# Node MLP residual layers: bias, ReLU and skip connection split between the Scalar and Vector engines, with a shifted node schedule

A Trainium2 kernel in raw Bass, reviewed for correctness before it was run.

## The reference

~~~python
import numpy as np
import jax
import jax.numpy as jnp
def _softmax(x, axis=-1):
    return jax.nn.softmax(x, axis=axis)
def _gelu(x):
    return jax.nn.gelu(x, approximate=True)
def _silu(x):
    return jax.nn.silu(x)
def _sigmoid(x):
    return jax.nn.sigmoid(x)
def _layernorm(x, axis=-1, eps=1e-05):
    m = jnp.mean(x, axis=axis, keepdims=True)
    v = jnp.var(x, axis=axis, keepdims=True)
    return (x - m) / jnp.sqrt(v + eps)
def _scatter_add(tgt, idx, src, axis=0):
    return tgt.at[idx].add(src)
def _segment_sum(src, seg, n):
    return jax.ops.segment_sum(src, seg, n)
kernel_name = 'mk_gnn_resnorm_d2_gnn_r8_ce1a88'
def setup_inputs(seed: int=0):
    np.random.seed(seed)
    _w = jnp.asarray
    def _rec_inputs():
        import jax
        import jax.numpy as jnp
        _gk = jax.random.key(seed)
        x = -0.0003713 + 1 * jax.random.normal(jax.random.fold_in(_gk, 1), (6250, 256), jnp.float32)
        _s = jax.random.randint(jax.random.fold_in(_gk, 2), (100000,), 0, 6250, jnp.int32)
        _d = jax.random.randint(jax.random.fold_in(_gk, 3), (100000,), 0, 6250, jnp.int32)
        _loop = jnp.arange(6250, dtype=jnp.int32)
        src = jnp.concatenate([_s, _d, _loop])
        dst = jnp.concatenate([_d, _s, _loop])
        _o = jnp.argsort(dst, stable=True)
        src = src[_o]
        dst = dst[_o]
        edge_attr_128 = -0.000128692 + 0.999872 * jax.random.normal(jax.random.fold_in(_gk, 12), (206250, 128), jnp.float32)
        edge_attr_64 = -5.3897e-05 + 0.999841 * jax.random.normal(jax.random.fold_in(_gk, 13), (206250, 64), jnp.float32)
        return (x, src, dst, edge_attr_128, edge_attr_64)
    x, src, dst, edge_attr_128, edge_attr_64 = _rec_inputs()
    def _L0_gnn_setup():
        import jax, jax.numpy as jnp
        import numpy as np
        N_NODES = 6250
        N_EDGES = 50000
        D_NODE = 256
        D_EDGE = 64
        LN_EPS = 1e-06
        def _layer_norm(x, scale, bias):
            mu = jnp.mean(x, axis=-1, keepdims=True)
            var = jnp.mean(jnp.square(x - mu), axis=-1, keepdims=True)
            return (x - mu) * jax.lax.rsqrt(var + LN_EPS) * scale + bias
        def _glorot(key, shape):
            fan_in, fan_out = shape
            std = jnp.sqrt(2.0 / (fan_in + fan_out))
            return std * jax.random.normal(key, shape, dtype=jnp.float32)
        def _relu_mlp_skip(x, Ws, bs):
            n = len(Ws)
            for i, (W, b) in enumerate(zip(Ws, bs)):
                y = x @ W + b
                if i < n - 1:
                    y = jax.nn.relu(y)
                x = x + y if y.shape[-1] == x.shape[-1] else y
            return x
        key = jax.random.key(seed)
        ks = jax.random.split(key, 10)
        inp = {'nodes': jax.random.normal(ks[0], (N_NODES, D_NODE), dtype=jnp.float32), 'edges': jax.random.normal(ks[1], (N_EDGES, D_EDGE), dtype=jnp.float32), 'senders': jax.random.randint(ks[2], (N_EDGES,), 0, N_NODES, dtype=jnp.int32), 'receivers': jax.random.randint(ks[3], (N_EDGES,), 0, N_NODES, dtype=jnp.int32), 'W_message': _glorot(ks[4], (D_NODE + D_EDGE, D_NODE)), 'mlp_W0': _glorot(ks[5], (D_NODE, D_NODE)), 'mlp_b0': jnp.zeros((D_NODE,), jnp.float32), 'mlp_W1': _glorot(ks[6], (D_NODE, D_NODE)), 'mlp_b1': jnp.zeros((D_NODE,), jnp.float32), 'mlp_W2': _glorot(ks[7], (D_NODE, D_NODE)), 'mlp_b2': jnp.zeros((D_NODE,), jnp.float32), 'ln_aggr_scale': jnp.ones((D_NODE,), jnp.float32), 'ln_aggr_bias': jnp.zeros((D_NODE,), jnp.float32), 'ln_out_scale': jnp.ones((D_NODE,), jnp.float32), 'ln_out_bias': jnp.zeros((D_NODE,), jnp.float32)}
        return inp
    _L0_gnn_all = _L0_gnn_setup()
    _L0_gnn_in = {k: v for k, v in _L0_gnn_all.items() if k in ('W_message', 'mlp_W0', 'mlp_b0', 'mlp_W1', 'mlp_b1', 'mlp_W2', 'mlp_b2', 'ln_aggr_scale', 'ln_aggr_bias', 'ln_out_scale', 'ln_out_bias')}
    del _L0_gnn_all
    def _L1_gnn_setup():
        import jax, jax.numpy as jnp
        import numpy as np
        SLOPE = 0.2
        N_NODES = 1250
        N_EDGES = 40000
        D_NODE = 256
        D_EDGE = 128
        D_HID = 256
        key = jax.random.key(seed)
        ks = jax.random.split(key, 10)
        node_features = jax.random.normal(ks[0], (N_NODES, D_NODE), dtype=jnp.float32)
        edge_features = jax.random.normal(ks[1], (N_EDGES, D_EDGE), dtype=jnp.float32)
        edge_index = jax.random.randint(ks[2], (2, N_EDGES), 0, N_NODES, dtype=jnp.int64)
        def lin(k, fan_in, fan_out):
            lim = 1.0 / np.sqrt(fan_in)
            kw, kb = jax.random.split(k)
            W = jax.random.uniform(kw, (fan_in, fan_out), minval=-lim, maxval=lim, dtype=jnp.float32)
            b = jax.random.uniform(kb, (fan_out,), minval=-lim, maxval=lim, dtype=jnp.float32)
            return (W, b)
        w_W, w_b = lin(ks[3], D_NODE, D_HID)
        ew_W, ew_b = lin(ks[4], D_EDGE, D_HID)
        a_W, a_b = lin(ks[5], 3 * D_HID, 1)
        return {'node_features': node_features, 'edge_features': edge_features, 'edge_index': edge_index, 'w_W': w_W, 'w_b': w_b, 'ew_W': ew_W, 'ew_b': ew_b, 'a_W': a_W, 'a_b': a_b}
    _L1_gnn_all = _L1_gnn_setup()
    _L1_gnn_in = {k: v for k, v in _L1_gnn_all.items() if k in ('w_W', 'w_b', 'ew_W', 'ew_b', 'a_W', 'a_b')}
    del _L1_gnn_all
    return {'x': x, 'src': src, 'dst': dst, 'edge_attr_128': edge_attr_128, 'edge_attr_64': edge_attr_64, 'L0_gnn_W_message': _L0_gnn_in['W_message'], 'L0_gnn_mlp_W0': _L0_gnn_in['mlp_W0'], 'L0_gnn_mlp_b0': _L0_gnn_in['mlp_b0'], 'L0_gnn_mlp_W1': _L0_gnn_in['mlp_W1'], 'L0_gnn_mlp_b1': _L0_gnn_in['mlp_b1'], 'L0_gnn_mlp_W2': _L0_gnn_in['mlp_W2'], 'L0_gnn_mlp_b2': _L0_gnn_in['mlp_b2'], 'L0_gnn_ln_aggr_scale': _L0_gnn_in['ln_aggr_scale'], 'L0_gnn_ln_aggr_bias': _L0_gnn_in['ln_aggr_bias'], 'L0_gnn_ln_out_scale': _L0_gnn_in['ln_out_scale'], 'L0_gnn_ln_out_bias': _L0_gnn_in['ln_out_bias'], 'L1_gnn_w_W': _L1_gnn_in['w_W'], 'L1_gnn_w_b': _L1_gnn_in['w_b'], 'L1_gnn_ew_W': _L1_gnn_in['ew_W'], 'L1_gnn_ew_b': _L1_gnn_in['ew_b'], 'L1_gnn_a_W': _L1_gnn_in['a_W'], 'L1_gnn_a_b': _L1_gnn_in['a_b']}
def reference(x, src, dst, edge_attr_128, edge_attr_64, L0_gnn_W_message, L0_gnn_mlp_W0, L0_gnn_mlp_b0, L0_gnn_mlp_W1, L0_gnn_mlp_b1, L0_gnn_mlp_W2, L0_gnn_mlp_b2, L0_gnn_ln_aggr_scale, L0_gnn_ln_aggr_bias, L0_gnn_ln_out_scale, L0_gnn_ln_out_bias, L1_gnn_w_W, L1_gnn_w_b, L1_gnn_ew_W, L1_gnn_ew_b, L1_gnn_a_W, L1_gnn_a_b):
    import jax
    import jax.numpy as jnp
    def _L0_gnn_ref(nodes, edges, senders, receivers, W_message, mlp_W0, mlp_b0, mlp_W1, mlp_b1, mlp_W2, mlp_b2, ln_aggr_scale, ln_aggr_bias, ln_out_scale, ln_out_bias):
        import jax, jax.numpy as jnp
        import numpy as np
        N_NODES = 6250
        N_EDGES = 50000
        D_NODE = 256
        D_EDGE = 64
        LN_EPS = 1e-06
        def _layer_norm(x, scale, bias):
            mu = jnp.mean(x, axis=-1, keepdims=True)
            var = jnp.mean(jnp.square(x - mu), axis=-1, keepdims=True)
            return (x - mu) * jax.lax.rsqrt(var + LN_EPS) * scale + bias
        def _glorot(key, shape):
            fan_in, fan_out = shape
            std = jnp.sqrt(2.0 / (fan_in + fan_out))
            return std * jax.random.normal(key, shape, dtype=jnp.float32)
        def _relu_mlp_skip(x, Ws, bs):
            n = len(Ws)
            for i, (W, b) in enumerate(zip(Ws, bs)):
                y = x @ W + b
                if i < n - 1:
                    y = jax.nn.relu(y)
                x = x + y if y.shape[-1] == x.shape[-1] else y
            return x
        total_nodes = nodes.shape[0]
        sender_features = nodes[senders]
        msg_in = jnp.concatenate([sender_features, edges], axis=-1)
        messages = msg_in @ W_message
        agg = jax.ops.segment_sum(messages, receivers, num_segments=total_nodes)
        h = _layer_norm(jax.nn.relu(agg) + nodes, ln_aggr_scale, ln_aggr_bias)
        nodes_out = _relu_mlp_skip(h, [mlp_W0, mlp_W1, mlp_W2], [mlp_b0, mlp_b1, mlp_b2])
        nodes_new = _layer_norm(nodes + nodes_out, ln_out_scale, ln_out_bias)
        return nodes_new
    def _L1_gnn_ref(node_features, edge_features, edge_index, w_W, w_b, ew_W, ew_b, a_W, a_b):
        import jax, jax.numpy as jnp
        import numpy as np
        SLOPE = 0.2
        N_NODES = 1250
        N_EDGES = 40000
        D_NODE = 256
        D_EDGE = 128
        D_HID = 256
        N = node_features.shape[0]
        lrelu = lambda x: jax.nn.leaky_relu(x, negative_slope=SLOPE)
        h = lrelu(node_features @ w_W + w_b)
        edge_h = lrelu(edge_features @ ew_W + ew_b)
        tgt = edge_index[0]
        nbr = edge_index[1]
        h_i = h[tgt]
        h_j = h[nbr]
        e_ij = jnp.concatenate([h_i, h_j, edge_h], axis=-1) @ a_W + a_b
        seg_max = jax.ops.segment_max(e_ij, tgt, num_segments=N)
        ex = jnp.exp(e_ij - seg_max[tgt])
        seg_sum = jax.ops.segment_sum(ex, tgt, num_segments=N)
        alpha = ex / seg_sum[tgt]
        msg = alpha * h_j
        out = jax.ops.segment_sum(msg, tgt, num_segments=N)
        return lrelu(out)
    edge_index = jnp.stack([src, dst])
    x = _layernorm(x + _L0_gnn_ref(x, edge_attr_64, src, dst, L0_gnn_W_message, L0_gnn_mlp_W0, L0_gnn_mlp_b0, L0_gnn_mlp_W1, L0_gnn_mlp_b1, L0_gnn_mlp_W2, L0_gnn_mlp_b2, L0_gnn_ln_aggr_scale, L0_gnn_ln_aggr_bias, L0_gnn_ln_out_scale, L0_gnn_ln_out_bias), axis=-1)
    x = _layernorm(x + _L1_gnn_ref(x, edge_attr_128, edge_index, L1_gnn_w_W, L1_gnn_w_b, L1_gnn_ew_W, L1_gnn_ew_b, L1_gnn_a_W, L1_gnn_a_b), axis=-1)
    return x
_drawn_inputs = setup_inputs
def setup_inputs(seed=0):
    import zlib
    import numpy as np
    out = dict(_drawn_inputs(seed))
    spreads = {'L0_gnn_mlp_b0': (0.0, 0.276),
     'L0_gnn_mlp_b1': (0.0, 0.342),
     'L0_gnn_mlp_b2': (0.0, 0.336),
     'L0_gnn_ln_aggr_scale': (1.0, 0.2),
     'L0_gnn_ln_aggr_bias': (0.0, 0.1),
     'L0_gnn_ln_out_scale': (1.0, 0.2),
     'L0_gnn_ln_out_bias': (0.0, 0.1)}
    factors = {'edge_attr_128': 6.929, 'L1_gnn_ew_W': 7.481, 'L1_gnn_ew_b': 37.354, 'L1_gnn_a_W': 5.187}
    for name, (base, spread) in spreads.items():
        noise = np.random.default_rng([zlib.crc32(name.encode()), seed]).standard_normal(out[name].shape)
        drawn = base * np.exp(spread * noise) if base else spread * noise
        out[name] = jnp.asarray(drawn.astype(out[name].dtype))
    for name, factor in factors.items():
        out[name] = (out[name] * factor).astype(out[name].dtype)
    return out
~~~

## The kernel before

This version passed the check below.

Parts that the change does not touch are left out, as marked.

~~~python
from contextlib import ExitStack
import concourse.bass as bass
from concourse import mybir
ALU = mybir.AluOpType
ACT = mybir.ActivationFunctionType
F32 = mybir.dt.float32
BF16 = mybir.dt.bfloat16
I32 = mybir.dt.int32
U32 = mybir.dt.uint32
U16 = mybir.dt.uint16
AX = mybir.AxisListType
P = 128
GC = 7
TURN = 4
L = 16
U = 2
TILES = L * U
EB = 4
SUMS = (5, 5, 5, 4, 4, 4, 4, 4)
HR = 4
SA = sum(SUMS)
NB_SUMS = len(SUMS)
SLOPE = 0.2
LN_EPS = 1e-6
RES_EPS = 1e-5
MASKED = -1e38
WHOLE = 12582912.0
LOWEST = -1e37
# ... lines 29 to 37 left out
def build(nc, a, n_nodes, n_edges):
    z = sizes(n_nodes, n_edges)
    NT, NB, GP, RT, EP, NPM, NCH = (z[n] for n in ("tiles", "blocks", "gp", "rec_tiles", "passes", "most_passes", "chunks"))
    USED, NTA = z["used"], z["sum_tiles"]
    NH = NB + 1
    D = a["x"].shape[1]
    DE0 = a["edge64"].shape[2]
    W0 = D + DE0
    KC = D // P
    HW = D + 2
    NS = NT // L
    NGC = RT // GC
    RC = -(-(RT + P) // P)
    SPAN = RC * P * P
    DUMP = RT * P
    FAR = 4096.0
    DST = 1 << (NB * P - 1).bit_length()
    NBP = NB + NB % 2
    N2 = 2 * NBP
    assert N2 <= P
    nodetab = nc.dram_tensor("nodetab", [NH * P, HW], F32, kind="Internal").ap()
    x1_rows = nc.dram_tensor("x1_rows", [NH * P, D], F32, kind="Internal").ap()
    recs = nc.dram_tensor("recs", [2 * SPAN, 1], F32, kind="Internal").ap()
    with ExitStack() as top:
        def sb(name, shape, dt=F32, ctx=top):
            return ctx.enter_context(nc.sbuf_tensor(name, shape, dt))
        def sem(name, ctx=top):
            return ctx.enter_context(nc.semaphore(name))
# ... lines 66 to 71 left out
        def stage_sem(name):
            return nc.alloc_semaphore(name=name)
        pairs = [top.enter_context(nc.psum_tensor(f"bank{i}", [P, 1024], F32)) for i in range(4)]
# ... lines 75 to 120 left out
        with ExitStack() as ctx:
# ... lines 122 to 187 left out
            PACK = 512 // NB
            PIECES = [(n, c, min(512, NPM - c)) for n in range(2) for c in range(0, NPM, 512)]
# ... lines 190 to 201 left out
            def _(pool):
                nc.gpsimd.iota(iota_i[:], pattern=[[1, P]], base=0, channel_multiplier=0).then_inc(iota_done, 1)
                nc.gpsimd.iota(lane_i[:], pattern=[[1, 1]], base=0, channel_multiplier=1).then_inc(iota_done, 1)
                nc.gpsimd.iota(gnum_i[:], pattern=[[1, GP]], base=0, channel_multiplier=GP).then_inc(iota_done, 1)
                nc.gpsimd.iota(gnum_ci[:], pattern=[[1, max(NGC, NPM)]], base=0, channel_multiplier=0).then_inc(iota_done, 1)
                pool.wait_ge(cand_ready, 1)
                nc.gpsimd.partition_all_reduce(best[:].rearrange("p a b -> p (a b)"), cand[:].rearrange("p a b -> p (a b)"),
                                               P, bass.bass_isa.ReduceOp.max).then_inc(best_ready, 1)
            @block.tensor
            def _(pe):
# ... lines 212 to 235 left out
            def _(dve):
# ... lines 237 to 284 left out
                link(v.tensor_tensor(ge[:], le[:], over_blocks(gmax[:]), ALU.mult))
                link(v.tensor_reduce(cand[:, 1, :], ge[:], AX.X, ALU.max))
                v.memset(lo[:], 0.0).then_inc(cand_ready, 1)
                link(v.tensor_copy(dst_f[:], dst_i[:, 0:NTA]))
# ... lines 289 to 303 left out
                link(v.tensor_tensor(cnt[:, 0:NB], best[:, 0, :], lo[:], ALU.subtract))
                link(v.tensor_scalar(cnt[:, 0:NB], cnt[:, 0:NB], 1.0, None, ALU.max))
                wide = [P, NB, NCH]
                link(v.tensor_tensor(over_j[:], cnt[:, 0:NB].unsqueeze(2).to_broadcast(wide), steps[:].unsqueeze(1).to_broadcast(wide),
# ... lines 308 to 310 left out
                link(v.tensor_copy(last_col[:], cum[:, NB - 1:NB]))
                link(v.tensor_scalar(passes[:], last_col[:], float(EP), None, ALU.max))
                link(v.tensor_tensor(first[:, 0:NB], cum[:, 0:NB], cnt[:, 0:NB], ALU.subtract))
                link(v.memset(begin[:], float(NTA)))
# ... lines 315 to 325 left out
                for j, (n, c, many) in enumerate(PIECES):
                    dve.wait_ge(tables_ready, j + 1)
                    out = block_f[:, c + 1:c + 1 + many] if n == 0 else jumps_p[:, c:c + many]
                    v.tensor_copy(out, banks[4 + j % 4][:, 0:many]).then_inc(tables_kept, 1)
                dve.wait_ge(tables_kept, len(PIECES))
# ... lines 331 to 367 left out
                link(v.tensor_copy(at_all[:, 0:U], dump[:].to_broadcast([P, U])))
                link(v.tensor_reduce(most[:], cnt_bc[:], AX.X, ALU.max))
                link(v.tensor_scalar(most[:], most[:], float(P - 1), None, ALU.add))
                link(v.tensor_copy(q_end[:], most[:]))
                link(v.tensor_scalar(q_end[:], q_end[:], 7, None, ALU.logical_shift_right))
                link(v.tensor_scalar(most[:], q_end[:], 1.0, None, ALU.max))
                link(v.memset(has[:], 0.0))
                link(v.tensor_tensor_scan(q_cum[:], most[:], has[:], 0.0, ALU.add, ALU.add))
# ... lines 376 to 384 left out
                link(v.tensor_scalar(turns_i[:], turns_i[:], TURN.bit_length() - 1, None, ALU.logical_shift_right))
                link(v.tensor_scalar(c_turns[:, 0:1], turns_i[:], 2, None, ALU.max))
                link(v.tensor_scalar(c_turns[:, 1:2], c_turns[:, 0:1], 1, None, ALU.subtract))
                link(v.tensor_copy(c_block[:], banks[2][:, 0:NGC]))
        with ExitStack() as ctx:
# ... lines 390 to 393 left out
            ab_col = sb("ab_col", [P, 1], F32, ctx)
            w_msg = sb("w_msg", [P, KC + 1, D], F32, ctx)
            w_mlp = sb("w_mlp", [P, 3, KC, D], F32, ctx)
            b_mlp = sb("b_mlp", [P, 3, KC], F32, ctx)
            w_node = sb("w_node", [P, KC, D], F32, ctx)
            rows = sb("rows", [P, SA, W0], F32, ctx)
            row["a_edge"], row["ew_b"] = rows[:, 0, 0:D], rows[:, 1, 0:D]
            hot = [sb(f"hot{u}", [P, max(SUMS), P], F32, ctx) for u in range(HR)]
            picked = [sb(f"picked{j}", [P, max(SUMS)], I32, ctx) for j in range(NB_SUMS)]
            rel = sb("rel", [P, SA], F32, ctx)
            base_cur = sb("base_cur", [P, 1], F32, ctx)
# ... lines 405 to 413 left out
            HALF = (NBP + L) // 2
# ... lines 415 to 424 left out
            sorted_bf = sb("sorted_bf", [P, 3, N2], BF16, ctx)
            r_rest = sb("r_rest", [P, TILES], F32, ctx)
            out_rows = [sb(f"out_rows{u}", [P, P], F32, ctx) for u in range(U)]
            at_now = [sb(f"at_now{u}", [P, 1], I32, ctx) for u in range(U)]
            x_blk = sb("x_blk", [P, D], F32, ctx)
            s_cur = sb("s_cur", [P, W0], F32, ctx)
            s_t = sb("s_t", [P, (KC + 1) * P], F32, ctx)
            u_n = sb("u_n", [P, D], F32, ctx)
            u2 = sb("u2", [P, D], F32, ctx)
            stats = sb("stats", [P, 6], F32, ctx)
            mv = sb("mv", [P, 2], F32, ctx)
            rstd = sb("rstd", [P, 1], F32, ctx)
            std = sb("std", [P, 1], F32, ctx)
            eps = [sb(f"eps{n}", [P, 1], F32, ctx) for n in range(3)]
            h_t = sb("h_t", [P, KC, P], F32, ctx)
            y_t = s_t[:, 0:KC * P].rearrange("p (c n) -> p c n", c=KC)
            x1_cur = u_n
            x1_t = h_t
            tab = sb("tab", [P, HW], F32, ctx)
            p_cur = sb("p_cur", [P, 1], F32, ctx)
            w_in = sem("w_in", ctx)
            consts = sem("consts", ctx)
            dve_done = sem("dve_done2", ctx)
            f_in = [sem(f"f_in{k}", ctx) for k in range(2)]
            x_in = [sem(f"x_in{j}", ctx) for j in range(NB_SUMS)]
            e_in = [sem(f"e_in{j}", ctx) for j in range(NB_SUMS)]
            o = {n: sem(n, ctx) for n in (
                "y_ready", "logit_ready", "hb_ready", "tri_ready", "tri_kept", "paired", "looked", "halved", "ranked",
                "slot_ready", "tagged_ready", "sorted", "rows_ready", "at_ready", "summed", "hot_ready",
                "picked_ready", "tot_ready", "base_ready", "rel_ready", "go_ready", "keys_ready", "folded", "packed", "turned", "parts_ready", "seeded", "primed")}
            rows_out = sem("rows_out", ctx)
            nx = {n: sem("n_" + n, ctx) for n in (
                "x", "s", "sps", "st", "agg", "h0", "h0ps", "h0t", "y0", "y1", "y2", "act0", "act1", "act2",
                "res0", "res1", "res2", "back", "x1", "x1ps", "x1t", "hid", "tab", "tab_out", "x1_out", "dve", "p", "var", "std")}
            block = ctx.enter_context(nc.Block())
            TR, ND, YT = banks[7][:, 0:(KC + 1) * P], banks[7][:, 0:D], banks[7][:, D:2 * D]
            TRI = banks[4][:, 0:N2]
            LOGITS = (banks[0], banks[1], banks[2], banks[3], banks[6])
            RING = [b for many in (5, 4, 5, 4, 5, 4, 5) for b in range(many)]
            assert len(RING) == TILES
            SINCE = [next(n for n in range(1, TILES + 1) if RING[(kk - n) % TILES] == RING[kk]) for kk in range(TILES)]
            def logits_of(kk):
                return LOGITS[RING[kk % TILES]][:, 0:D + 2]
            SORT, TURNED, S_PS = banks[4][:, 0:3 * N2], banks[4][0:N2, 3 * N2:3 * N2 + P], banks[5][:, 0:W0]
            assert 3 * N2 + P <= 512
            Y0, LOG0, SUM0 = 2 * EB, max(n - kk for kk, n in enumerate(SINCE)), NB_SUMS
            STARTS = [sum(SUMS[:j]) for j in range(NB_SUMS)]
            BATCH = [j for j, n in enumerate(SUMS) for _ in range(n)]
            FIRST, LAST = 3, 30
            SUM_AT = [FIRST + s * (LAST - FIRST + 1) // SA for s in range(SA)]
            def count_of(eng):
                return eng.value_load(passes[0:1, 0:1], min_val=EP, max_val=NPM - 1)
            def block_at(eng, p):
                return eng.value_load(block_i[:, bass.ds(p, 1)], min_val=0, max_val=NB)
            def tile_at(eng, p):
                return eng.value_load(tile_i[:, bass.ds(p, 1)], min_val=0, max_val=USED)
            def edges_at(eng, p):
                return eng.value_load(edges_i[:, bass.ds(p, 1)], min_val=0, max_val=EP + 1)
            @block.sync
            def _(sp):
# ... lines 485 to 491 left out
                load(ab_col[:], a["a_b"].to_broadcast([P, 1]))
                for c in range(KC):
                    load(w_msg[:, c, :], a["W_message"][c * P:(c + 1) * P, :])
                    load(w_node[:, c, :], a["w_W"][c * P:(c + 1) * P, :])
                    for n in range(3):
                        load(w_mlp[:, n, c, :], a[f"mlp_W{n}"][c * P:(c + 1) * P, :])
                load(w_msg[0:DE0, KC, :], a["W_message"][D:D + DE0, :])
                for n in range(3):
                    load(b_mlp[:, n, :], a[f"mlp_b{n}"])
                def load_x(p):
                    sp.wait_ge(nx["x1"], p)
                    d = block_at(sp, p)
                    sp.dma_start(x_blk[:], a["x"][bass.ds(d * P, P), :]).then_inc(nx["x"], 16)
# ... lines 505 to 516 left out
                load_x(n)
                wait_alone(sp, (nx["tab_out"], n * 16 + 16))
            W_LOADS = 1 + 3 + 6 + 1 + KC * 5 + 1 + 3
            @block.gpsimd
# ... lines 521 to 548 left out
            def _(pe):
# ... lines 550 to 598 left out
                def turn_rows(w, u):
# ... lines 600 to 602 left out
                    ins.then_inc(o["turned"], 1)
                def turn_s(d):
                    pe.wait_ge(nx["s"], d + 1)
                    for c in range(KC):
                        nc.tensor.transpose(TR[:, c * P:(c + 1) * P], s_cur[:, c * P:(c + 1) * P], ident[:])
                    nc.tensor.transpose(TR[0:DE0, KC * P:(KC + 1) * P], s_cur[:, D:W0], ident[:]).then_inc(nx["sps"], 1)
                def messages(d):
                    pe.wait_ge(nx["st"], d + 1)
                    for c in range(KC):
                        mm(ND[:, 0:D], s_t[:, c * P:(c + 1) * P], w_msg[:, c, :], start=(c == 0), stop=False)
                    mm(ND[:, 0:D], s_t[0:DE0, KC * P:(KC + 1) * P], w_msg[0:DE0, KC, :], start=False,
                       stop=True).then_inc(nx["agg"], 1)
                def turn(out, src, done):
                    for c in range(KC):
                        ins = nc.tensor.transpose(out[:, c * P:(c + 1) * P], src(c), ident[:])
                    ins.then_inc(nx[done], 1)
                def layer(n, before):
                    def fn(d):
                        pe.wait_ge(nx[before], d + 1)
                        for m in range(KC):
                            for c in range(KC):
                                ins = mm(YT[:, m * P:(m + 1) * P], w_mlp[:, n, c, m * P:(m + 1) * P], h_t[:, c, :],
                                         start=(c == 0), stop=(c == KC - 1))
                        ins.then_inc(nx[f"y{n}"], 1)
                    return fn
                def turn_h0(d):
                    pe.wait_ge(nx["h0"], d + 1)
                    turn(YT, lambda c: u_n[:, c * P:(c + 1) * P], "h0ps")
                def back(d):
                    pe.wait_ge(nx["res2"], d + 1)
                    turn(ND, lambda c: h_t[:, c, :], "back")
                def turn_x1(d):
                    pe.wait_ge(nx["x1"], d + 1)
                    turn(YT, lambda c: x1_cur[:, c * P:(c + 1) * P], "x1ps")
                def hidden(d):
                    pe.wait_ge(nx["x1t"], d + 1)
                    for c in range(KC):
                        ins = mm(ND[:, 0:D], x1_t[:, c, :], w_node[:, c, :], start=(c == 0), stop=(c == KC - 1))
                    ins.then_inc(nx["hid"], 1)
                node = {3: turn_s, 5: messages, 9: turn_h0, 11: layer(0, "h0t"), 14: layer(1, "res0"), 17: layer(2, "res1"), 20: back,
                        27: turn_x1, 29: hidden}
                def body(p):
                    for kk in range(TILES):
                        edge(p, kk)
                        add_rows(p, kk)
                        for u, first in enumerate((4, 12)):
                            if first <= kk < first + 4:
                                sort(p, u, tuple(range((kk - first) * 4, (kk - first) * 4 + 4)))
                        if kk == 9:
                            triangle(p)
                        if kk in (9, 17):
                            turn_rows(p, (9, 17).index(kk))
                        if kk in node:
                            node[kk](p)
                for bank in LOGITS:
                    ins = mm(bank[:, 0:D + 2], ones[:], w_edge[:], start=True, stop=True)
# ... lines 659 to 662 left out
                for u in range(U):
                    sort(n, u, tuple(range(L)), last=True)
                    turn_rows(n, u)
                for kk in sorted(node):
                    node[kk](n)
            @block.scalar
            def _(act):
# ... lines 670 to 672 left out
                AHEAD = 3
# ... lines 674 to 679 left out
                    s.copy(starts[:].rearrange("p u b -> p (u b)"), TRI).then_inc(o["tri_kept"], 1)
                def pack(w, u):
                    act.wait_ge(o["sorted"], w * U + (u + 1))
                    s.copy(sorted_bf[:].rearrange("p n c -> p (n c)"), SORT).then_inc(o["packed"], 1)
                def keep_rows(w, u):
                    act.wait_ge(o["turned"], w * U + (u + 1))
                    act.wait_ge(rows_out, w * (U * 16) + (u + 1) * 16)
                    s.copy(out_rows[u][0:N2, :], TURNED).then_inc(o["rows_ready"], 1)
                def take_s(d):
                    act.wait_ge(nx["sps"], d + 1)
                    s.copy(s_t[:, 0:KC * P], TR[:, 0:KC * P])
                    s.copy(s_t[0:DE0, KC * P:(KC + 1) * P], TR[0:DE0, KC * P:(KC + 1) * P]).then_inc(nx["st"], 1)
                def take_h0(d):
                    act.wait_ge(nx["h0ps"], d + 1)
                    s.copy(h_t[:].rearrange("p c n -> p (c n)"), YT).then_inc(nx["h0t"], 1)
                def layer(n):
                    def fn(d):
                        act.wait_ge(nx[f"y{n}"], d + 1)
                        for m in range(KC):
                            ins = s.activation(y_t[:, m, :], YT[:, m * P:(m + 1) * P], ACT.Relu if n < 2 else ACT.Identity,
                                               bias=b_mlp[:, n, m:m + 1])
                        ins.then_inc(nx[f"act{n}"], 1)
                    return fn
                def take_x1(d):
                    act.wait_ge(nx["x1ps"], d + 1)
                    s.copy(x1_t[:].rearrange("p c n -> p (c n)"), YT).then_inc(nx["x1t"], 1)
                    at = block_at(act, d)
                    act.dma_start(x1_rows[bass.ds(at * P, P), :], x1_cur[:]).then_inc(nx["x1_out"], 16)
                def take_p(d):
                    at = block_at(act, d)
                    act.wait_ge(nx["tab"], d + 1)
                    act.dma_start(nodetab[bass.ds(at * P, P), :], tab[:]).then_inc(nx["tab_out"], 16)
                    s.activation(p_all[:, bass.ds(at, 1)], p_cur[:], ACT.Identity, bias=ab_col[:, 0:1]).then_inc(nx["p"], 1)
                def deviation(*norms):
                    def fn(d):
                        for n in norms:
                            act.wait_ge(nx["var"], d * 3 + n + 1)
                            s.activation(std[:], mv[:, 1:2], ACT.Sqrt, bias=eps[n][:, 0:1]).then_inc(nx["std"], 1)
                    return fn
                node = {4: take_s, 6: deviation(0), 10: take_h0, 12: layer(0), 15: layer(1), 18: layer(2), 21: deviation(1), 23: deviation(2),
                        28: take_x1, 31: take_p}
                def body(p):
                    for kk in range(TILES):
                        seed(p, kk + AHEAD)
                        if kk in (8, 16):
                            pack(p, (8, 16).index(kk))
                        if kk in (10, 18):
                            keep_rows(p, (10, 18).index(kk))
                        if kk == 10:
                            keep_triangle(p)
                        if kk in node:
                            node[kk](p)
                act.wait_ge(o["primed"], 1)
                for kk in range(AHEAD):
                    seed(0, kk)
                n = count_of(act)
                with act.Fori(0, n) as p:
                    body(p)
                for u in range(U):
                    pack(n, u)
                    keep_rows(n, u)
                for kk in sorted(node):
                    node[kk](n)
                wait_alone(act, (nx["p"], n + 1), (nx["x1_out"], n * 16 + 16))
            @block.vector
            def _(dve):
                v = nc.vector
                done = [0]
# ... lines 748 to 750 left out
                    dve.wait_ge(dve_done, done[0])
                flat = "p t n -> p (t n)"
                junk = hot[0][:].rearrange(flat)[:, 0:D]
                link(v.memset(tab[:], 1.0))
                for n, e in enumerate((LN_EPS, LN_EPS, RES_EPS)):
                    link(v.memset(eps[n][:], e))
                link(v.tensor_tensor(not_after[:], iota[:, 0:L].unsqueeze(1).to_broadcast([P, L, L]),
                                     iota[:, 0:L].unsqueeze(2).to_broadcast([P, L, L]), ALU.is_le))
                link(v.memset(slot[:], 0.0))
                link(v.memset(tagged[:], 0.0))
                link(v.memset(hb[:], 0.0))
                link(v.memset(r_cur[:], 0.0))
                link(v.memset(r_rest[:], 0.0))
                link(v.memset(s_cur[:], 0.0))
                dve.wait_ge(w_in, W_LOADS * 16)
                link(v.tensor_tensor_reduce(junk, w_edge[:, 0:D], row["a_edge"], 1.0, 0.0, ALU.mult, ALU.add,
                                            w_edge[:, D:D + 1]))
                link(v.tensor_scalar(a_relu[:, 0:D], row["a_edge"], 1.0 - SLOPE, None, ALU.mult))
                link(v.memset(a_relu[:, D:D + 1], 1.0))
                link(v.memset(a_relu[:, D + 1:D + 2], -1.0))
                link(v.tensor_copy(b_edge[:, 0:D], row["ew_b"]))
                link(v.tensor_tensor_reduce(junk, row["ew_b"], row["a_edge"], 1.0, 0.0, ALU.mult, ALU.add,
                                            b_edge[:, D:D + 1]))
                link(v.tensor_scalar(w_edge[:, D:D + 1], w_edge[:, D:D + 1], SLOPE, None, ALU.mult))
                link(v.tensor_scalar(b_edge[:, D:D + 1], b_edge[:, D:D + 1], SLOPE, None, ALU.mult))
                for t in (w_edge, b_edge):
                    link(v.tensor_scalar(t[:, D + 1:D + 2], t[:, D:D + 1], -1.0, None, ALU.mult))
                v.memset(rstd[:], 0.0).then_inc(consts, 1)
                def find(p, at):
                    wait_alone(dve, (o["tagged_ready"], p + 1))
                    v.tensor_tensor(in_pairs(hb[:]), pairs_over(iota_b[:], TILES), over_pairs(hi_two[:, bass.ds(at, TILES), :], NBP),
                                    ALU.is_equal).then_inc(o["hb_ready"], 1)
                def totals(p, n):
                    many = L // 2 >> n
                    if n == 0:
                        wait_alone(dve, (o["hb_ready"], p + 1))
                        by_group = hb[:].rearrange("p (u t) b -> p u t b", u=U)
                        low, high = by_group[:, :, 0:many, :], by_group[:, :, many:L, :]
                    else:
                        wait_alone(dve, (o["folded"], p * 2 + n))
                        low, high = fold[:, :, 0:many, :], fold[:, :, many:2 * many, :]
                    v.tensor_tensor(fold[:, :, 0:many, :], low, high, ALU.add).then_inc(o["folded" if n < 2 else "tot_ready"], 1)
                def in_lane(p, u, at):
                    pairs = hi_two[:, bass.ds(at + u * L, L), :]
# ... lines 795 to 820 left out
                SLOT_TILES = TILES // 4
# ... lines 822 to 834 left out
                def upper(t):
                    return t[:].bitcast(BF16)[:, 1::2].unsqueeze(2).to_broadcast([P, TILES, 2])
                def split_logits(w, at):
                    wait_alone(dve, (o["logit_ready"], w * TILES + LOG0))
# ... lines 839 to 853 left out
                def edge(p, kk):
                    dve.wait_ge(o["y_ready"], p * TILES + (kk + 1 + Y0))
                    v.scalar_tensor_tensor(unused[:, kk % EB, :], logits_of(kk), 0.0, a_relu[:], ALU.max, ALU.mult,
                                           accum_out=r_cur[:, kk:kk + 1]).then_inc(o["logit_ready"], 1)
                def pick(p, j, tile):
# ... lines 859 to 877 left out
                def take_sums(p):
                    dve.wait_ge(o["summed"], p * NB_SUMS + (NB_SUMS + SUM0))
                    dve.wait_ge(nx["sps"], p + 1)
                    wait_alone(dve, (o["go_ready"], p + 1))
                    v.scalar_tensor_tensor(s_cur[:], s_cur[:], go[:, 0:1], S_PS, ALU.mult, ALU.add).then_inc(nx["s"], 1)
                NDV = 16
# ... lines 884 to 888 left out
                def measure(d):
                    step(d, v.bn_stats(stats[:], u2[:]))
                    v.bn_aggr(mv[:], stats[:]).then_inc(nx["var"], 1)
                def scaled(d, n):
                    dve.wait_ge(nx["std"], d * 3 + n + 1)
                    step(d, v.reciprocal(rstd[:], std[:]))
                def add_x(d):
                    dve.wait_ge(nx["agg"], d + 1)
                    dve.wait_ge(nx["x"], d * 16 + 16)
                    step(d, v.scalar_tensor_tensor(u2[:], ND[:, 0:D], 0.0, x_blk[:], ALU.max, ALU.add))
                    measure(d)
                def first_norm(d):
                    scaled(d, 0)
                    step(d, v.scalar_tensor_tensor(u2[:], u2[:], mv[:, 0:1], row["aggr_scale"], ALU.subtract, ALU.mult))
                    dve.wait_ge(nx["x1_out"], d * 16)
                    v.scalar_tensor_tensor(u_n[:], u2[:], rstd[:, 0:1], row["aggr_bias"], ALU.mult, ALU.add).then_inc(nx["h0"], 1)
                def residual(n):
                    def fn(d):
                        dve.wait_ge(nx[f"act{n}"], d + 1)
                        v.tensor_tensor(h_t[:], h_t[:], y_t, ALU.add).then_inc(nx[f"res{n}"], 1)
                    return fn
                def out_sum(d):
                    dve.wait_ge(nx["back"], d + 1)
                    step(d, v.tensor_tensor(u2[:], ND[:, 0:D], x_blk[:], ALU.add))
                    measure(d)
                def out_norm(d):
                    scaled(d, 1)
                    step(d, v.scalar_tensor_tensor(u2[:], u2[:], mv[:, 0:1], row["out_scale"], ALU.subtract, ALU.mult))
                    step(d, v.scalar_tensor_tensor(u2[:], u2[:], rstd[:, 0:1], row["out_bias"], ALU.mult, ALU.add))
                    step(d, v.tensor_tensor(u2[:], u2[:], x_blk[:], ALU.add))
                    measure(d)
                def last_norm(d):
                    scaled(d, 2)
                    dve.wait_ge(nx["p"], d)
                    v.tensor_scalar(x1_cur[:], u2[:], mv[:, 0:1], rstd[:, 0:1], ALU.subtract, ALU.mult).then_inc(nx["x1"], 1)
                def table(d):
                    dve.wait_ge(nx["hid"], d + 1)
                    dve.wait_ge(nx["tab_out"], d * 16)
                    step(d, v.tensor_tensor(u2[:], ND[:, 0:D], row["w_b"], ALU.add))
                    step(d, v.scalar_tensor_tensor(tab[:, 0:D], u2[:], SLOPE, u2[:], ALU.mult, ALU.max))
                    step(d, v.tensor_tensor_reduce(u2[:], tab[:, 0:D], row["a_nbr"], 1.0, 0.0, ALU.mult, ALU.add,
                                                   tab[:, D:D + 1]))
                    step(d, v.tensor_tensor_reduce(u2[:], tab[:, 0:D], row["a_tgt"], 1.0, 0.0, ALU.mult, ALU.add,
                                                   p_cur[:]))
                    v.memset(stats[:], 0.0).then_inc(nx["tab"], 1)
                    assert count[0] == NDV, count[0]
                node = {5: add_x, 6: first_norm, 11: residual(0), 14: residual(1), 17: residual(2), 20: out_sum, 22: out_norm, 24: last_norm,
                        30: table}
                SUM_KK = [SUM_AT[s] for s in STARTS]
                pick_at = {(SUM_KK[j + 1] + 1 if j + 1 < NB_SUMS else TILES - 1): j for j in range(NB_SUMS)}
                hot_at = {SUM_KK[j - 2] + 1: j for j in range(2, NB_SUMS)}
                def body(p, e, tile):
                    at = e * TILES
                    split_logits(p, at)
                    for kk in range(TILES):
                        edge(p, kk)
                        if kk < 3:
                            tag_logits(p, kk)
                        if kk == 3:
                            find(p, at)
                        if 4 <= kk < 7:
                            totals(p, kk - 4)
# ... lines 951 to 974 left out
                        if kk in pick_at:
                            pick(p + 1, pick_at[kk], tile)
                        if kk in node:
                            node[kk](p)
                        if kk == 24:
                            base_of(p + 1)
# ... lines 981 to 1015 left out
                count[0] = 0
                for kk in sorted(node):
                    node[kk](n)
        early.close()
        with ExitStack() as ctx:
# ... lines 1021 to 1046 left out
            TRI, SORT = banks[6][:, 0:NB], banks[4][0:N2, 0:P]
# ... lines 1048 to 1056 left out
            def _(dve):
                v = nc.vector
                NG_STEPS = 8
# ... lines 1060 to 1086 left out
                def q_now(g):
                    return dve.value_load(q_start[0:1, bass.ds(g, 1)], min_val=0, max_val=NS * (L + 1))
                def again(q):
                    wait_alone(dve, (sorted_ready, q + 1))
# ... lines 1091 to 1156 left out
        with ExitStack() as ctx:
# ... lines 1158 to 1175 left out
            T_PS, M_PS, O_PS = pairs[0:2], banks[4:6], banks[6:8]
# ... lines 1177 to 1181 left out
            CHUNKS = [(n, c, min(4, RC - c)) for n in range(2) for c in range(0, RC, 4)]
# ... lines 1183 to 1197 left out
            BEST, NEW, REST, DIAG = (4, 1), (4, 2), (4, 3), (4, 4)
            DECAY, KEPT = (2, 1), (2, 2)
            def back(i, u, n):
                return (i, u - n) if u >= n else (i - 1, u - n + TURN)
            def wait_group(eng, sems, i, u, n=0, step=(1, 1)):
# ... lines 1203 to 1283 left out
            def _(act):
# ... lines 1285 to 1292 left out
                def decays(i, u):
                    wait_group(act, max_steps, i, u, step=NEW)
                    here = m_all[:, bass.ds(block_of(act, i, u), 1)]
                    s.activation(decay[u][:], m_new[u][:], ACT.Exp, scale=-1.0, bias=here).then_inc(decay_steps[u], 1)
                    wait_alone(act, (decay_steps[u], i * DECAY[0] + DECAY[1]))
                    s.activation(here, m_new[u][:], ACT.Identity).then_inc(decay_steps[u], 1)
                def weights(i, u):
                    wait_group(act, below_ready, i, u)
# ... lines 1301 to 1310 left out
            def _(dve):
# ... lines 1312 to 1335 left out
                def maximum(i, u, first):
                    wait_group(dve, turned, i, u)
                    v.tensor_reduce(best[u][:], T_PS[u % 2][:, 0:GC * P], AX.X, ALU.max).then_inc(max_steps[u], 1)
                    d = block_of(dve, i, u)
                    p_here = p_all[:, bass.ds(d, 1)]
# ... lines 1341 to 1343 left out
                    v.scalar_tensor_tensor(m_new[u][:], best[u][:], p_here, m_all[:, bass.ds(d, 1)], ALU.add,
                                           ALU.max).then_inc(max_steps[u], 1)
                    wait_group(dve, max_steps, i, u, step=NEW)
                    v.tensor_tensor(m_rest[u][:], m_new[u][:], p_here, ALU.subtract).then_inc(max_steps[u], 1)
# ... lines 1348 to 1374 left out
        with ExitStack() as ctx:
# ... lines 1376 to 1394 left out
            LAST = n_nodes - (NB - 1) * P
            SPANS = [(b, min(b + 7, NB)) for b in range(0, NB, 7)]
# ... lines 1397 to 1399 left out
            def _(sp):
                for c, (b0, b1) in enumerate(SPANS):
# ... lines 1402 to 1406 left out
                    if b1 == NB:
                        sp.dma_start(a["out"][(NB - 1) * P:n_nodes, :], o_all[0:LAST, NB - 1, 0:D]).then_inc(out_done, 16)
                sp.wait_ge(out_done, (len(SPANS) + (1 if SPANS[-1][1] - SPANS[-1][0] > 1 else 0)) * 16)
            @block.gpsimd
            def _(pool):
# ... lines 1412 to 1415 left out
            def _(act):
                s = nc.scalar
                def scale(c):
# ... lines 1419 to 1421 left out
                    ins.then_inc(scaled, 1)
                def deviation(c):
                    b0, b1 = SPANS[c]
                    act.wait_ge(var_ready, c + 1)
                    s.activation(std[:, b0:b1], mv[:, b0:b1, 1], ACT.Sqrt, bias=eps[:, 0:1]).then_inc(std_ready, 1)
                def finish(c):
                    b0, b1 = SPANS[c]
# ... lines 1429 to 1441 left out
            def _(dve):
                v = nc.vector
                def bend(c):
                    rows = rows_of(*SPANS[c])
                    dve.wait_ge(scaled, c + 1)
                    v.scalar_tensor_tensor(rows, rows, SLOPE, rows, ALU.mult, ALU.max).then_inc(bent, 1)
                def measure(c):
                    b0, b1 = SPANS[c]
# ... lines 1450 to 1457 left out
                def shifts(c):
                    b0, b1 = SPANS[c]
                    dve.wait_ge(std_ready, c + 1)
                    v.reciprocal(rstd[:, b0:b1], std[:, b0:b1]).then_inc(rstd_ready, 1)
                    dve.wait_ge(rstd_ready, c + 1)
                    v.scalar_tensor_tensor(shift[:, b0:b1], mv[:, b0:b1, 0], -1.0, rstd[:, b0:b1], ALU.mult, ALU.mult
                                           ).then_inc(shift_ready, 1)
                v.memset(eps[:], RES_EPS).then_inc(inv_ready, 1)
                v.tensor_scalar(inv[:], o_all[:, 0:NB, D + 1], 1e-30, None, ALU.max).then_inc(inv_ready, 1)
                dve.wait_ge(inv_ready, 2)
                v.reciprocal(inv[:], inv[:]).then_inc(inv_ready, 1)
# ... lines 1469 to 1507 left out
def kernel(**inputs):
# ... lines 1509 to 1514 left out
    a = {k: nc.dram_tensor(f"in_{k}", v.shape, mybir.dt.from_np(v.dtype), kind="ExternalInput").ap()
         for k, v in arrays.items()}
    a["out"] = nc.dram_tensor("out", inputs["x"].shape, F32, kind="ExternalOutput").ap()
# ... lines 1518 to 1521 left out
~~~

## The change

The change shortens the serial chain of the three MLP layers by rewriting `h + relu(y + b)` as `max(y, -b) + (h + b)`. The Scalar engine prepares `lifted = h + b` while the Tensor engine multiplies. The Vector engine then finishes each layer straight from PSUM with one `scalar_tensor_tensor` per chunk, so the Scalar pass between matmul and residual disappears. The node stages move to new positions in the trip, and a Sqrt activation runs once before the loop.

~~~diff
--- before.py
+++ after.py
@@ -436,9 +436,10 @@
             rstd = sb("rstd", [P, 1], F32, ctx)
             std = sb("std", [P, 1], F32, ctx)
             eps = [sb(f"eps{n}", [P, 1], F32, ctx) for n in range(3)]
             h_t = sb("h_t", [P, KC, P], F32, ctx)
-            y_t = s_t[:, 0:KC * P].rearrange("p (c n) -> p c n", c=KC)
+            lifted = s_t[:, 0:KC * P].rearrange("p (c n) -> p c n", c=KC)
+            b_low = sb("b_low", [P, 2, KC], F32, ctx)
             x1_cur = u_n
             x1_t = h_t
             tab = sb("tab", [P, HW], F32, ctx)
             p_cur = sb("p_cur", [P, 1], F32, ctx)
@@ -453,10 +454,10 @@
                 "slot_ready", "tagged_ready", "sorted", "rows_ready", "at_ready", "summed", "hot_ready",
                 "picked_ready", "tot_ready", "base_ready", "rel_ready", "go_ready", "keys_ready", "folded", "packed", "turned", "parts_ready", "seeded", "primed")}
             rows_out = sem("rows_out", ctx)
             nx = {n: sem("n_" + n, ctx) for n in (
-                "x", "s", "sps", "st", "agg", "h0", "h0ps", "h0t", "y0", "y1", "y2", "act0", "act1", "act2",
-                "res0", "res1", "res2", "back", "x1", "x1ps", "x1t", "hid", "tab", "tab_out", "x1_out", "dve", "p", "var", "std")}
+                "x", "s", "sps", "st", "agg", "h0", "h0ps", "h0t", "y0", "y1", "y2", "lift0", "lift1",
+                "res0", "res1", "res2", "back", "x1", "x1ps", "x1t", "hid", "tab", "tab_out", "x1_out", "dve", "p", "var", "std", "root")}
             block = ctx.enter_context(nc.Block())
             TR, ND, YT = banks[7][:, 0:(KC + 1) * P], banks[7][:, 0:D], banks[7][:, D:2 * D]
             TRI = banks[4][:, 0:N2]
             LOGITS = (banks[0], banks[1], banks[2], banks[3], banks[6])
@@ -638,10 +639,10 @@
                     pe.wait_ge(nx["x1t"], d + 1)
                     for c in range(KC):
                         ins = mm(ND[:, 0:D], x1_t[:, c, :], w_node[:, c, :], start=(c == 0), stop=(c == KC - 1))
                     ins.then_inc(nx["hid"], 1)
-                node = {3: turn_s, 5: messages, 9: turn_h0, 11: layer(0, "h0t"), 14: layer(1, "res0"), 17: layer(2, "res1"), 20: back,
-                        27: turn_x1, 29: hidden}
+                node = {3: turn_s, 5: messages, 10: turn_h0, 12: layer(0, "h0t"), 15: layer(1, "res0"), 18: layer(2, "res1"), 21: back,
+                        28: turn_x1, 30: hidden}
                 def body(p):
                     for kk in range(TILES):
                         edge(p, kk)
                         add_rows(p, kk)
@@ -691,16 +692,16 @@
                     s.copy(s_t[0:DE0, KC * P:(KC + 1) * P], TR[0:DE0, KC * P:(KC + 1) * P]).then_inc(nx["st"], 1)
                 def take_h0(d):
                     act.wait_ge(nx["h0ps"], d + 1)
                     s.copy(h_t[:].rearrange("p c n -> p (c n)"), YT).then_inc(nx["h0t"], 1)
-                def layer(n):
-                    def fn(d):
-                        act.wait_ge(nx[f"y{n}"], d + 1)
-                        for m in range(KC):
-                            ins = s.activation(y_t[:, m, :], YT[:, m * P:(m + 1) * P], ACT.Relu if n < 2 else ACT.Identity,
-                                               bias=b_mlp[:, n, m:m + 1])
-                        ins.then_inc(nx[f"act{n}"], 1)
-                    return fn
+                    for m in range(KC):
+                        ins = s.activation(lifted[:, m, :], YT[:, m * P:(m + 1) * P], ACT.Identity, bias=b_mlp[:, 0, m:m + 1])
+                    ins.then_inc(nx["lift0"], 1)
+                def lift_h1(d):
+                    act.wait_ge(nx["res0"], d + 1)
+                    for m in range(KC):
+                        ins = s.activation(lifted[:, m, :], h_t[:, m, :], ACT.Identity, bias=b_mlp[:, 1, m:m + 1])
+                    ins.then_inc(nx["lift1"], 1)
                 def take_x1(d):
                     act.wait_ge(nx["x1ps"], d + 1)
                     s.copy(x1_t[:].rearrange("p c n -> p (c n)"), YT).then_inc(nx["x1t"], 1)
                     at = block_at(act, d)
@@ -715,10 +716,10 @@
                         for n in norms:
                             act.wait_ge(nx["var"], d * 3 + n + 1)
                             s.activation(std[:], mv[:, 1:2], ACT.Sqrt, bias=eps[n][:, 0:1]).then_inc(nx["std"], 1)
                     return fn
-                node = {4: take_s, 6: deviation(0), 10: take_h0, 12: layer(0), 15: layer(1), 18: layer(2), 21: deviation(1), 23: deviation(2),
-                        28: take_x1, 31: take_p}
+                node = {4: take_s, 7: deviation(0), 11: take_h0, 14: lift_h1, 23: deviation(1), 25: deviation(2),
+                        29: take_x1, 31: take_p}
                 def body(p):
                     for kk in range(TILES):
                         seed(p, kk + AHEAD)
                         if kk in (8, 16):
@@ -728,8 +729,10 @@
                         if kk == 10:
                             keep_triangle(p)
                         if kk in node:
                             node[kk](p)
+                s.activation(std[:], eps[0][:], ACT.Sqrt, bias=eps[0][:, 0:1]).then_inc(nx["root"], 1)
+                act.wait_ge(nx["root"], 1)
                 act.wait_ge(o["primed"], 1)
                 for kk in range(AHEAD):
                     seed(0, kk)
                 n = count_of(act)
@@ -762,8 +765,9 @@
                 link(v.memset(r_cur[:], 0.0))
                 link(v.memset(r_rest[:], 0.0))
                 link(v.memset(s_cur[:], 0.0))
                 dve.wait_ge(w_in, W_LOADS * 16)
+                link(v.tensor_scalar(b_low[:], b_mlp[:, 0:2, :], -1.0, None, ALU.mult))
                 link(v.tensor_tensor_reduce(junk, w_edge[:, 0:D], row["a_edge"], 1.0, 0.0, ALU.mult, ALU.add,
                                             w_edge[:, D:D + 1]))
                 link(v.tensor_scalar(a_relu[:, 0:D], row["a_edge"], 1.0 - SLOPE, None, ALU.mult))
                 link(v.memset(a_relu[:, D:D + 1], 1.0))
@@ -903,10 +907,18 @@
                     dve.wait_ge(nx["x1_out"], d * 16)
                     v.scalar_tensor_tensor(u_n[:], u2[:], rstd[:, 0:1], row["aggr_bias"], ALU.mult, ALU.add).then_inc(nx["h0"], 1)
                 def residual(n):
                     def fn(d):
-                        dve.wait_ge(nx[f"act{n}"], d + 1)
-                        v.tensor_tensor(h_t[:], h_t[:], y_t, ALU.add).then_inc(nx[f"res{n}"], 1)
+                        dve.wait_ge(nx[f"y{n}"], d + 1)
+                        if n < 2:
+                            dve.wait_ge(nx[f"lift{n}"], d + 1)
+                        for m in range(KC):
+                            y = YT[:, m * P:(m + 1) * P]
+                            if n < 2:
+                                ins = v.scalar_tensor_tensor(h_t[:, m, :], y, b_low[:, n, m:m + 1], lifted[:, m, :], ALU.max, ALU.add)
+                            else:
+                                ins = v.scalar_tensor_tensor(h_t[:, m, :], y, b_mlp[:, n, m:m + 1], h_t[:, m, :], ALU.add, ALU.add)
+                        ins.then_inc(nx[f"res{n}"], 1)
                     return fn
                 def out_sum(d):
                     dve.wait_ge(nx["back"], d + 1)
                     step(d, v.tensor_tensor(u2[:], ND[:, 0:D], x_blk[:], ALU.add))
@@ -931,9 +943,9 @@
                     step(d, v.tensor_tensor_reduce(u2[:], tab[:, 0:D], row["a_tgt"], 1.0, 0.0, ALU.mult, ALU.add,
                                                    p_cur[:]))
                     v.memset(stats[:], 0.0).then_inc(nx["tab"], 1)
                     assert count[0] == NDV, count[0]
-                node = {5: add_x, 6: first_norm, 11: residual(0), 14: residual(1), 17: residual(2), 20: out_sum, 22: out_norm, 24: last_norm,
+                node = {5: add_x, 7: first_norm, 12: residual(0), 15: residual(1), 18: residual(2), 21: out_sum, 23: out_norm, 25: last_norm,
                         30: table}
                 SUM_KK = [SUM_AT[s] for s in STARTS]
                 pick_at = {(SUM_KK[j + 1] + 1 if j + 1 < NB_SUMS else TILES - 1): j for j in range(NB_SUMS)}
                 hot_at = {SUM_KK[j - 2] + 1: j for j in range(2, NB_SUMS)}
~~~

## The check

The check is the build for the chip, then a run in the instruction-level simulator with its race detector on. The run must end, and the outputs must be finite and agree with the reference within bounds. The ways it can end:

A. it passes
B. a data race: two accesses to the same memory (SBUF, PSUM or DRAM) that nothing orders, a PSUM bank conflict among them
C. a semaphore race: a wait that different increments can meet, or an increment or clear that is not ordered with a wait and can change what the wait sees
D. deadlock or hang: instructions wait on each other for ever, whether the build finds the cycle, the simulator stops, or the run times out
E. NaN or inf turns up in an output or on the way
F. wrong values: finite, but they differ from the reference by more than the check allows
G. a read of memory that was never written or still holds another tile's data, or an access out of bounds
H. the build refuses the kernel: no space, an operand or instruction that the hardware rules do not allow, or a check of the builder such as low-precision accumulation
I. the chip stops the program with an error

## The review, before the run

**Algebra.** `max(y, -b) + (h + b)` equals `h + relu(y + b)`. `b_low` is `-b` for layers 0 and 1. Layer 2 computes `(y + b) + h`, which has no ReLU, as in the reference. Rounding differences are of fp32 size.

**Operands.** Each new `scalar_tensor_tensor` has one PSUM tensor (`y`), a `[P, 1]` SBUF scalar and one SBUF tensor. That respects the Trainium skill's PSUM page, which allows a Vector instruction one PSUM tensor input. `b_low` adds 16 bytes per partition. `residual` does not use `step`, so `NDV = 16` still holds.

**`lifted` (alias of `s_t`).** `messages` reads `s_t` before `agg`, and the chain agg, var, std, h0, h0ps precedes `take_h0`. `lift_h1` overwrites `lifted` after `res0`, which sits on the last read of layer 0. The next trip's `take_s` follows `sps`, which follows DVE's `s`, later in DVE order than `residual(1)`. Safe.

**`h_t`.** `residual(0)` waits for `y0` and `lift0`. `residual(1)` waits for `y1` and `lift1`, so both PE and ACT have finished reading. `residual(2)` reads what `residual(1)` wrote, ordered through `res1` and `y2`. Safe.

**YT in layers 1 and 2.** PE waits for `res0` or `res1`, each on the last DVE read of YT. `lift_h1` reads `h_t`, not PSUM. Safe.

**YT in layer 0: the place of least trust.** `turn_h0` puts the transposed h0 into YT, columns D to 2D of bank 7. In `take_h0`, ACT runs `s.copy(h_t[:]..., YT).then_inc(nx["h0t"], 1)`. It then issues two more reads of the same PSUM: `s.activation(lifted[:, m, :], YT[:, m * P:(m + 1) * P], ...)`. Only after them does `lift0` rise.

PE's layer 0 is still `layer(0, "h0t")`, so `pe.wait_ge(nx["h0t"], d + 1)` is met when the copy ends. Its matmuls then write `YT[:, m * P:(m + 1) * P]` with `start=(c == 0)`. The only waiter on `lift0` is DVE's `residual(0)`, which also waits for `y0` and so acts after PE has written.

Other PE waits could order the two by accident. At kk=12 PE has passed `edge(p, 12)`, whose seed ACT issued at kk=9. ACT's kk=11 step issues `seed(p, 14)` before `take_h0`. The first seed after the lifts is `seed(p, 15)` at ACT kk=12, needed only from PE's kk=14 on. `keep_triangle`, `keep_rows` and `pack` at 8 and 10 also precede `take_h0`. Nothing visible orders the lifts before the matmul.

The overlap is also likely in time. PE usually sits at the `h0t` wait and is released as ACT starts the first lift. By the skill's ScalarE page, a 128-element activation with a pointer bias costs roughly 0.39 µs, so the two lifts span several hundred nanoseconds of PE writes. It is both a write-after-read race on the same bytes and a PE/ACT conflict in bank 7. It occurs on the first trip. Moving the increment of `h0t` to the last lift, or making layer 0 wait for `lift0`, would close it.

**Schedule and deadlock.** DVE 5, ACT 7, DVE 7, PE 10, ACT 11, PE 12, DVE 12, ACT 14, PE 15, DVE 15, and so on to PE 30, DVE 30, ACT 31. Each producer sits at or before its consumer's kk. ACT's seeds ahead need only logits that DVE has already read. For example, `seed(p, 10)` at ACT kk=7 reuses the bank of kk=6. No cycle.

**Semaphores.** `lift0`, `lift1` and `y*` rise once per trip against `d + 1`. `root` rises once and is awaited once.

**Warm-up Sqrt.** It reads `eps[0]`, set by DVE. A wait in the omitted opening lines of the Scalar block is presumably there, because `primed` now comes too late. This is a smaller doubt that would also show as a race or an unwritten read.

Chances: A 4, B 88, C 1, D 1, E 1, F 2, G 2, H 1, I 0.

Forecast: B

## The result

The version failed with a data race.

~~~text
PsumBankConflict: PSUM bank conflict (core 0): PE WRITE(bank3) and the earlier Activation READ(bank3) both use PSUM bank 7, partitions 0-31, and nothing orders them: the earlier instruction is Activation instruction #36 and engine PE is only synchronized with Activation instructions through #34. Two engines may not access one 2048-byte PSUM bank within the same 32-partition quadrant at the same time, reads included and whether or not their bytes overlap (here partitions 0-127 on Activation and 0-127 on PE): the bank is one single-ported RAM per partition and the hardware does not arbitrate. On trn2 the NEFF runs to completion and NRT reports TRAINIUM_NC_ERROR_TYPE_PSUM_COLLISION (NRT_EXEC_COMPLETED_WITH_ERR, code 1004), a colliding read can return corrupted data and a colliding Activation or DVE write is mostly dropped; measured for every pairing of a PE write, an Activation read or write and a DVE read or write in one block, clean across quadrants and across banks. Order the two with a semaphore wait, or put them on different banks. (neuron-cc's scheduler fences such pairs, in a pass concourse does not run; Tile serializes the accesses to each PSUM bank.)
Prior Instruction I-3457 : ACT Activation out=[dt.float32@s_t_set+128:[[384, 128], [1, 128]]] in=[dt.float32@bank3_set+896:[[1024, 128], [1, 128]], dt.float32@b_mlp_set+1:[[6, 128], [1, 1]], 1, 0] func=ActivationFunctionType.Identity  update:S[n_lift0]++1
Current Instruction I-3117 :  PE Matmult wait:S[n_h0t]>=R[PE_tmp_2990] out=[dt.float32@bank3_set+768:[[1024, 128], [1, 128]]] in=[dt.float32@h_t_set:[[256, 128], [1, 128]], dt.float32@w_mlp_set:[[1536, 128], [1, 128]]] start_tensor_calc=True stop_tensor_calc=False tile_size=(128, 128) tile_position=(0, 0) 
~~~

## The repair

A later version passed the same check. Against the failing version:

~~~diff
--- before.py
+++ after.py
@@ -687,20 +687,22 @@
                     act.wait_ge(rows_out, w * (U * 16) + (u + 1) * 16)
                     s.copy(out_rows[u][0:N2, :], TURNED).then_inc(o["rows_ready"], 1)
                 def take_s(d):
                     act.wait_ge(nx["sps"], d + 1)
                     s.copy(s_t[:, 0:KC * P], TR[:, 0:KC * P])
                     s.copy(s_t[0:DE0, KC * P:(KC + 1) * P], TR[0:DE0, KC * P:(KC + 1) * P]).then_inc(nx["st"], 1)
                 def take_h0(d):
                     act.wait_ge(nx["h0ps"], d + 1)
                     s.copy(h_t[:].rearrange("p c n -> p (c n)"), YT).then_inc(nx["h0t"], 1)
+                def lift_h0(d):
+                    act.wait_ge(nx["h0t"], d + 1)
                     for m in range(KC):
-                        ins = s.activation(lifted[:, m, :], YT[:, m * P:(m + 1) * P], ACT.Identity, bias=b_mlp[:, 0, m:m + 1])
+                        ins = s.activation(lifted[:, m, :], h_t[:, m, :], ACT.Identity, bias=b_mlp[:, 0, m:m + 1])
                     ins.then_inc(nx["lift0"], 1)
                 def lift_h1(d):
                     act.wait_ge(nx["res0"], d + 1)
                     for m in range(KC):
                         ins = s.activation(lifted[:, m, :], h_t[:, m, :], ACT.Identity, bias=b_mlp[:, 1, m:m + 1])
                     ins.then_inc(nx["lift1"], 1)
                 def take_x1(d):
                     act.wait_ge(nx["x1ps"], d + 1)
                     s.copy(x1_t[:].rearrange("p c n -> p (c n)"), YT).then_inc(nx["x1t"], 1)
@@ -711,19 +713,19 @@
                     act.wait_ge(nx["tab"], d + 1)
                     act.dma_start(nodetab[bass.ds(at * P, P), :], tab[:]).then_inc(nx["tab_out"], 16)
                     s.activation(p_all[:, bass.ds(at, 1)], p_cur[:], ACT.Identity, bias=ab_col[:, 0:1]).then_inc(nx["p"], 1)
                 def deviation(*norms):
                     def fn(d):
                         for n in norms:
                             act.wait_ge(nx["var"], d * 3 + n + 1)
                             s.activation(std[:], mv[:, 1:2], ACT.Sqrt, bias=eps[n][:, 0:1]).then_inc(nx["std"], 1)
                     return fn
-                node = {4: take_s, 7: deviation(0), 11: take_h0, 14: lift_h1, 23: deviation(1), 25: deviation(2),
+                node = {4: take_s, 7: deviation(0), 11: take_h0, 12: lift_h0, 15: lift_h1, 23: deviation(1), 25: deviation(2),
                         29: take_x1, 31: take_p}
                 def body(p):
                     for kk in range(TILES):
                         seed(p, kk + AHEAD)
                         if kk in (8, 16):
                             pack(p, (8, 16).index(kk))
                         if kk in (10, 18):
                             keep_rows(p, (10, 18).index(kk))
                         if kk == 10:
~~~

## Which parts matter

Each of these was run through the same check:

- only the part of the repair at lines 696 to 697 (from `for m in range(KC):`) of the failing version: deadlocked ("DeadlockException: Deadlock detected! / simulate(): machine quiescent with 25 timeline(s) still parked — deadlock: /   core 0 I-2783: parked on SemWait { wait: SyncWait { sync_type: semaphore, id: 138, ant_name: Some("picked_ready"), wait_mode: sem_ge_reg, wait_value: None, wait_reg: Some("Pool_tmp_2779") }, receive_overhead_ns: 8 }")

## Why

**The fault.** In the failing version `take_h0` holds three Scalar-engine reads of `YT`, but its release covers only the first. The copy `s.copy(h_t[:].rearrange("p c n -> p (c n)"), YT).then_inc(nx["h0t"], 1)` comes first. Two activations follow, `s.activation(lifted[:, m, :], YT[:, m * P:(m + 1) * P], ACT.Identity, ...)`, and only the second raises `lift0`.

The Tensor engine's `layer(0, "h0t")` waits on `h0t` alone and then writes `YT[:, m * P:(m + 1) * P]`. The one waiter on `lift0` is `residual(0)` on the Vector engine. It also waits for `y0`, so it runs after those matmuls and cannot hold them back.

**Matching the message.** `YT` is `banks[7][:, D:2 * D]`. Bank 7 is the upper half of the fourth 1024-column pair, so `YT` starts at 512 + 256 = 768 in `bank3`. The prior instruction reads `bank3_set+896`, writes `s_t_set+128`, takes its bias from `b_mlp_set+1` and updates `n_lift0`. That is the lift with m = 1.

The current instruction waits on `n_h0t` and writes from +768 with `start_tensor_calc=True`. That is the matmul of layer 0 with m = 0, c = 0. The lift reads columns 896 to 1023 and the matmul writes 768 to 895, so the reported pair shares the bank but no bytes.

The Tensor engine is synchronized through Activation instruction #34, and the reader is #36. In code order this fits the copy as #34 and the lifts as #35 and #36. The lift with m = 0 is then equally unordered, and it reads the very columns this matmul overwrites.

**The repair.** `take_h0` keeps only the copy. The new `lift_h0` waits for `h0t` and reads `h_t[:, m, :]` from SBUF instead of `YT`. The copy is now the Scalar engine's only read of `YT` between `turn_h0` and layer 0, and its completion is what `h0t` signals. This cures the fault.

Both engines now read `h_t` at once, which is harmless. `residual(0)` overwrites it only after both `y0` and `lift0`.

**Which parts count.** The part at lines 696 to 697 was run alone and deadlocked. Read as the new `def lift_h0`, its wait and the changed activation, it leaves `lift_h0` defined but never called, because the old `node` table has no entry for it. Nothing then raises `lift0`.

In code order, the Vector engine at kk = 12 first runs `pick`, then `residual(0)`, which waits on `lift0`. The next `pick` stands at kk = 16, after that wait. The Pool wait on `picked_ready` in the message fits as a follower of this stop, and so does `lift_h1`, which waits on `res0`. The message names one of 25 parked timelines and does not mention `lift0`, so this chain is an inference from the code.

The entry `12: lift_h0` is therefore needed together with that part. Moving `lift_h1` from 14 to 15 does not touch the conflicting pair. Whether the repaired version would pass with 14 was not run.

**Not settled.** Raising `h0t` on the last lift, or making layer 0 also wait for `lift0`, should order the pair too (not run). The residual algebra and the early Sqrt are unchanged in the version that passed.

## On a chip

Yes, when the accesses overlap in time: the Trainium skill's PSUM page reports that a Tensor-engine write beside a Scalar-engine read of one bank and quadrant raises a collision error with status 1004, even on disjoint columns, and that colliding reads mostly return wrong data. By the code, a late lift with m = 0 could also read matmul output in place of h0. How often the two would overlap on hardware is not shown.

## The review in hindsight

The review was right. The deciding step was to list the Scalar engine's three reads of `YT` in `take_h0`, note that `h0t` rises after the first, and find that the only waiter on `lift0` is `residual(0)`, which sits behind the matmul. It then looked for accidental ordering through `seed`, `pack`, `keep_rows` and `keep_triangle` and found none. The tool agrees that the Tensor engine is synchronized only through Activation #34.

One detail goes beyond what the message shows. "A write-after-read race on the same bytes" holds for each lift against the matmul with the same m, while the pair the tool reported has different m and shares only the bank.

The doubt about the early Sqrt was closed by the repaired version, which keeps those lines and passed. Both remedies the review named remain not run; the repair that passed moved the lifts off PSUM instead.

## What to carry to other kernels

When a stage gains another read of a PSUM region, check that the semaphore releasing the next writer rises on the last read, not on the one that used to be last. A later semaphore does not help if its only waiter runs after that writer. Check by bank and quadrant rather than by columns: here the reported accesses shared no bytes and still conflicted. When a step is split into its own function, make sure the schedule calls it, since the half repair run alone ended in a deadlock.
